# Late shared-expert phase: which DMA queue issues the transposing loads of the hidden rows, and the ACT loop around them

A Trainium2 kernel in raw Bass, reviewed for correctness before it was run.

## The reference

~~~python
import numpy as np
import jax
import jax.numpy as jnp
def _softmax(x, axis=-1):
    return jax.nn.softmax(x, axis=axis)
def _gelu(x):
    return jax.nn.gelu(x, approximate=True)
def _silu(x):
    return jax.nn.silu(x)
def _sigmoid(x):
    return jax.nn.sigmoid(x)
def _layernorm(x, axis=-1, eps=1e-05):
    m = jnp.mean(x, axis=axis, keepdims=True)
    v = jnp.var(x, axis=axis, keepdims=True)
    return (x - m) / jnp.sqrt(v + eps)
def _scatter_add(tgt, idx, src, axis=0):
    return tgt.at[idx].add(src)
def _segment_sum(src, seg, n):
    return jax.ops.segment_sum(src, seg, n)
kernel_name = 'mk_xattn_ffn_d1_seqx_r4_061976'
def setup_inputs(seed: int=0):
    np.random.seed(seed)
    _w = jnp.asarray
    def _rec_inputs():
        import jax
        import jax.numpy as jnp
        _rk = jax.random.key(seed)
        x = 7.22e-05 + 1 * jax.random.normal(jax.random.fold_in(_rk, 1), (8, 256, 512), jnp.float32)
        _lenS = 256 - jax.random.randint(jax.random.fold_in(_rk, 7), (8,), 0, max(1, 256 // 4) + 1, jnp.int32)
        _lenS2 = 256 - jax.random.randint(jax.random.fold_in(_rk, 8), (8,), 0, max(1, 256 // 4) + 1, jnp.int32)
        _ctx_2048P = jax.random.normal(jax.random.fold_in(_rk, 11), (8, 16, 512), jnp.float32)
        _ctx_2048c = jax.random.dirichlet(jax.random.fold_in(_rk, 511), 0.3 * jnp.ones((16,), jnp.float32), (8, 256))
        _ctx_2048t = jnp.einsum('bsk,bkd->bsd', _ctx_2048c, _ctx_2048P)
        _ctx_2048t = _ctx_2048t * jax.lax.rsqrt(jnp.mean(jnp.square(_ctx_2048t)) + 1e-12) * 0.953939
        ctx_2048 = 4.13588e-05 + 0.999923 * (_ctx_2048t + 0.3 * jax.random.normal(jax.random.fold_in(_rk, 611), (8, 256, 512), jnp.float32))
        return (x, ctx_2048)
    x, ctx_2048 = _rec_inputs()
    def _L0_xattn_setup():
        import jax, jax.numpy as jnp
        import numpy as np
        import math
        EMBED = 512
        HEADS = 32
        GROUPS = 8
        GROUP_HEADS = HEADS // GROUPS
        HEAD_DIM = EMBED // HEADS
        B, S = (4, 256)
        key = jax.random.key(seed)
        ks = jax.random.split(key, 8)
        sc = 0.02
        return {'q': jax.random.normal(ks[0], (B, S, EMBED), jnp.float32), 'k': jax.random.normal(ks[1], (B, S, EMBED), jnp.float32), 'v': jax.random.normal(ks[2], (B, S, EMBED), jnp.float32), 'Wq': jax.random.normal(ks[3], (EMBED, EMBED), jnp.float32) * sc, 'Wk': jax.random.normal(ks[4], (GROUPS * HEAD_DIM, EMBED), jnp.float32) * sc, 'Wv': jax.random.normal(ks[5], (GROUPS * HEAD_DIM, EMBED), jnp.float32) * sc, 'Wfc': jax.random.normal(ks[6], (EMBED, EMBED), jnp.float32) * sc, 'bfc': jnp.zeros((EMBED,), jnp.float32)}
    _L0_xattn_all = _L0_xattn_setup()
    _L0_xattn_in = {k: v for k, v in _L0_xattn_all.items() if k in ('Wq', 'Wk', 'Wv', 'Wfc', 'bfc')}
    del _L0_xattn_all
    def _L0_ffn_setup():
        import jax, jax.numpy as jnp
        import numpy as np
        N_EXPERTS = 8
        TOP_K = 2
        N_GROUP = 4
        TOPK_GROUP = 2
        ROUTED_SCALE = 1.0
        def _group_limited_topk(scores):
            T, N = scores.shape
            E = N // N_GROUP
            group_scores = scores.reshape(T, N_GROUP, E).max(axis=-1)
            _, gidx = jax.lax.top_k(group_scores, TOPK_GROUP)
            gmask = jax.nn.one_hot(gidx, N_GROUP, dtype=scores.dtype).sum(1)
            smask = jnp.repeat(gmask, E, axis=1)
            masked = jnp.where(smask > 0, scores, jnp.zeros((), scores.dtype))
            topk_w, topk_i = jax.lax.top_k(masked, TOP_K)
            return (topk_w, topk_i)
        key = jax.random.key(seed)
        ks = jax.random.split(key, 8)
        B, S, H, F, FS, N = (2, 256, 512, 352, 704, N_EXPERTS)
        std = jnp.float32(0.02)
        return {'hidden_states': jax.random.normal(ks[0], (B, S, H), jnp.float32), 'gate_weight': jax.random.normal(ks[1], (N, H), jnp.float32) * std, 'gate_w': jax.random.normal(ks[2], (N, F, H), jnp.float32) * std, 'up_w': jax.random.normal(ks[3], (N, F, H), jnp.float32) * std, 'down_w': jax.random.normal(ks[4], (N, H, F), jnp.float32) * std, 'sh_gate_w': jax.random.normal(ks[5], (FS, H), jnp.float32) * std, 'sh_up_w': jax.random.normal(ks[6], (FS, H), jnp.float32) * std, 'sh_down_w': jax.random.normal(ks[7], (H, FS), jnp.float32) * std}
    _L0_ffn_all = _L0_ffn_setup()
    _L0_ffn_in = {k: v for k, v in _L0_ffn_all.items() if k in ('gate_weight', 'gate_w', 'up_w', 'down_w', 'sh_gate_w', 'sh_up_w', 'sh_down_w')}
    del _L0_ffn_all
    return {'x': x, 'ctx_2048': ctx_2048, 'L0_xattn_Wq': _L0_xattn_in['Wq'], 'L0_xattn_Wk': _L0_xattn_in['Wk'], 'L0_xattn_Wv': _L0_xattn_in['Wv'], 'L0_xattn_Wfc': _L0_xattn_in['Wfc'], 'L0_xattn_bfc': _L0_xattn_in['bfc'], 'L0_ffn_gate_weight': _L0_ffn_in['gate_weight'], 'L0_ffn_gate_w': _L0_ffn_in['gate_w'], 'L0_ffn_up_w': _L0_ffn_in['up_w'], 'L0_ffn_down_w': _L0_ffn_in['down_w'], 'L0_ffn_sh_gate_w': _L0_ffn_in['sh_gate_w'], 'L0_ffn_sh_up_w': _L0_ffn_in['sh_up_w'], 'L0_ffn_sh_down_w': _L0_ffn_in['sh_down_w']}
def reference(x, ctx_2048, L0_xattn_Wq, L0_xattn_Wk, L0_xattn_Wv, L0_xattn_Wfc, L0_xattn_bfc, L0_ffn_gate_weight, L0_ffn_gate_w, L0_ffn_up_w, L0_ffn_down_w, L0_ffn_sh_gate_w, L0_ffn_sh_up_w, L0_ffn_sh_down_w):
    import jax
    import jax.numpy as jnp
    def _L0_xattn_ref(q, k, v, Wq, Wk, Wv, Wfc, bfc):
        import jax, jax.numpy as jnp
        import numpy as np
        import math
        EMBED = 512
        HEADS = 32
        GROUPS = 8
        GROUP_HEADS = HEADS // GROUPS
        HEAD_DIM = EMBED // HEADS
        B, S = (4, 256)
        N, S_, _ = q.shape
        qh = (q @ Wq.T).reshape(N, S_, HEADS, HEAD_DIM).transpose(0, 2, 1, 3)
        kh = (k @ Wk.T).reshape(N, S_, GROUPS, HEAD_DIM).transpose(0, 2, 1, 3)
        vh = (v @ Wv.T).reshape(N, S_, GROUPS, HEAD_DIM).transpose(0, 2, 1, 3)
        kh = jnp.repeat(kh, GROUP_HEADS, axis=1)
        vh = jnp.repeat(vh, GROUP_HEADS, axis=1)
        score = jnp.einsum('bhqd,bhkd->bhqk', qh, kh) / math.sqrt(HEAD_DIM)
        attn = jax.nn.softmax(score, axis=-1)
        out = jnp.einsum('bhqk,bhkd->bhqd', attn, vh)
        out = out.transpose(0, 2, 1, 3).reshape(N, S_, EMBED)
        return out @ Wfc.T + bfc
    def _L0_ffn_ref(hidden_states, gate_weight, gate_w, up_w, down_w, sh_gate_w, sh_up_w, sh_down_w):
        import jax, jax.numpy as jnp
        import numpy as np
        N_EXPERTS = 8
        TOP_K = 2
        N_GROUP = 4
        TOPK_GROUP = 2
        ROUTED_SCALE = 1.0
        def _group_limited_topk(scores):
            T, N = scores.shape
            E = N // N_GROUP
            group_scores = scores.reshape(T, N_GROUP, E).max(axis=-1)
            _, gidx = jax.lax.top_k(group_scores, TOPK_GROUP)
            gmask = jax.nn.one_hot(gidx, N_GROUP, dtype=scores.dtype).sum(1)
            smask = jnp.repeat(gmask, E, axis=1)
            masked = jnp.where(smask > 0, scores, jnp.zeros((), scores.dtype))
            topk_w, topk_i = jax.lax.top_k(masked, TOP_K)
            return (topk_w, topk_i)
        B, S, H = hidden_states.shape
        h = hidden_states.reshape(-1, H)
        logits = h.astype(jnp.float32) @ gate_weight.astype(jnp.float32).T
        scores = jax.nn.softmax(logits, axis=-1)
        topk_w, topk_i = _group_limited_topk(scores)
        topk_w = (topk_w * ROUTED_SCALE).astype(h.dtype)
        wmat = (jax.nn.one_hot(topk_i, N_EXPERTS, dtype=topk_w.dtype) * topk_w[..., None]).sum(axis=1)
        g = jnp.einsum('th,nfh->ntf', h, gate_w)
        u = jnp.einsum('th,nfh->ntf', h, up_w)
        e = jnp.einsum('ntf,nhf->nth', jax.nn.silu(g) * u, down_w)
        routed = jnp.einsum('nth,tn->th', e, wmat)
        sg = h @ sh_gate_w.T
        su = h @ sh_up_w.T
        shared = jax.nn.silu(sg) * su @ sh_down_w.T
        return (routed + shared).reshape(B, S, H)
    x = x + _L0_xattn_ref(_layernorm(x, axis=-1), ctx_2048, ctx_2048, L0_xattn_Wq, L0_xattn_Wk, L0_xattn_Wv, L0_xattn_Wfc, L0_xattn_bfc)
    x = x + _L0_ffn_ref(_layernorm(x, axis=-1), L0_ffn_gate_weight, L0_ffn_gate_w, L0_ffn_up_w, L0_ffn_down_w, L0_ffn_sh_gate_w, L0_ffn_sh_up_w, L0_ffn_sh_down_w)
    return x
_drawn_inputs = setup_inputs
def setup_inputs(seed=0):
    import zlib
    import numpy as np
    out = dict(_drawn_inputs(seed))
    spreads = {'L0_xattn_bfc': (0.0, 0.1)}
    factors = {'L0_xattn_Wq': 7.54,
     'L0_xattn_Wk': 7.594,
     'L0_ffn_gate_weight': 5.648,
     'L0_ffn_gate_w': 4.899,
     'L0_ffn_up_w': 4.799,
     'L0_ffn_down_w': 4.803,
     'L0_ffn_sh_gate_w': 4.299,
     'L0_ffn_sh_up_w': 4.216,
     'L0_ffn_sh_down_w': 4.208}
    for name, (base, spread) in spreads.items():
        noise = np.random.default_rng([zlib.crc32(name.encode()), seed]).standard_normal(out[name].shape)
        drawn = base * np.exp(spread * noise) if base else spread * noise
        out[name] = jnp.asarray(drawn.astype(out[name].dtype))
    for name, factor in factors.items():
        out[name] = (out[name] * factor).astype(out[name].dtype)
    return out
~~~

## The kernel before

This version passed the check below.

Parts that the change does not touch are left out, as marked.

~~~python
from contextlib import ExitStack
import concourse.bass as bass
from concourse import mybir
F32 = mybir.dt.float32
BF16 = mybir.dt.bfloat16
I32 = mybir.dt.int32
F16 = mybir.dt.float16
ALU = mybir.AluOpType
ACT = mybir.ActivationFunctionType
AX = mybir.AxisListType
P = 128
D = 512
KD = D // P
BATCH, SEQ = 8, 256
T = BATCH * SEQ
TILES = T // P
HEADS, GROUPS, HD = 32, 8, 16
HPG = HEADS // GROUPS
SCALE = HD ** -0.5
EPS = 1e-5
NE, F = 8, 352
SH = 2
FT = [(0, 128), (128, 128), (256, 96)]
GU_W = KD * 2 * F
HALF = GU_W // 2
CUTS = 2 * (NE + SH)
X_SCALE = 1024.0
TOP_EXP = 14
NF = len(FT)
FP = NF * P
DN_W = NF * D
ROOT_BITS = float(0x5F3759DF + (15 << 23))
SLOTS = 2 * T // P + NE - 1
BLOCKS, BT = 4, 512
TPB = BT // P
KQ = 1 + KD
PARTS_Q = (0, 0, 1)
PARTS_K = (0, 1, 0)
STACK = len(PARTS_Q) * HD
ROWS = STACK + 2
SIDES, SIDE = 2, P // 2
MG, HH, UB = 2, 2, BT // SEQ
UG = MG * UB
UNITS = BLOCKS * KD
NM = 2 * SIDES * MG * HH * UB
XT_BANKS = (6, 7, 1, 2)
Q_BANKS = ((1, 2, 3, 4),) * 3 + ((2, 3, 4, 2),)
ONE = 2.0 ** 15
Q_CUT = 2.0 ** -20
K_TOP = 11
FILLS = 4
VW = 32
FREE = 16
HELD = 5
CUTS_P2 = CUTS - 2 * HELD
EARLY = TILES // 2
CUT_W = 8
PA, PB, PC = SH * EARLY, SLOTS, SH * (TILES - EARLY)
def build(nc, x, ctxT, wqT, wkvT, wfcT, bfc, gwT, wgu, wdn, out):
    def dram(name, shape, dt=F32):
        return nc.dram_tensor(name, shape, dt, kind="Internal").ap()
    q_parts = dram("q_parts", (2, KD, BLOCKS, P, BT), F16)
    k_parts = dram("k_parts", (2, BLOCKS, P, BT), F16)
    attn_dram = dram("attn_dram", (TILES, P, D))
    xb_dram = dram("xb_dram", (TILES, P, D))
    x2_dram = dram("x2_dram", (TILES, P, D))
    xn2_rows = dram("xn2_rows", (T, D))
    xn2_dram = xn2_rows.rearrange("(t p) d -> t p d", p=P)
    xnT_dram = dram("xnT_dram", (TILES, P, 2 * D), F16)
    slot_y = dram("slot_y", (SLOTS * P, D))
    x_blocks = x.rearrange("(n a p) d -> n p a d", a=TPB, p=P)
# ... lines 72 to 74 left out
    with ExitStack() as ctx:
        def sb(name, shape, dt=F32):
            return ctx.enter_context(nc.sbuf_tensor("sb_" + name, shape, dt))
        def sem(name):
            return ctx.enter_context(nc.semaphore(name))
        psum = ctx.enter_context(nc.psum_tensor("psum", [P, 8 * 512], F32))
# ... lines 81 to 85 left out
        def words(at, n):
            return weights[:, at:at + n]
        weights16 = weights[:].bitcast(F16)
        def dn_raw(slot):
            return words(DN0 + slot * DN_W, DN_W)
# ... lines 91 to 99 left out
        at = 0
        q_st = [words(at + s * q_words, q_words).bitcast(F16).rearrange("p (g h t) -> p g h t", g=MG, h=HH) for s in range(4)]
        at += 4 * q_words
        probs = [words(at + s * p_words, p_words).rearrange("p (k n) -> p k n", k=2) for s in range(2)]
# ... lines 104 to 109 left out
        KV_0 = at
        k_st = [words(at + s * k_words, k_words).bitcast(F16).rearrange("p (g t) -> p g t", g=MG) for s in range(4)]
        at += 4 * k_words
        assert at <= P3_0
        x_in = [words(at + s * TPB * D, TPB * D).rearrange("p (a d) -> p a d", a=TPB) for s in range(3)]
        at += 3 * TPB * D
        xnT = [words(at + s * KD * BT, KD * BT).bitcast(F16).rearrange("p (s k t) -> p s k t", s=2, k=KD) for s in range(2)]
        at += 2 * KD * BT
        cxT = [words(at + s * KD * BT, KD * BT).rearrange("p (k t) -> p k t", k=KD) for s in range(2)]
# ... lines 119 to 125 left out
        wq_words = words(at, KD * D)
        wq16 = wq_words.bitcast(F16).rearrange("p (s k n) -> p s k n", s=2, k=KD)
        at += KD * D
        parts = [words(at + s * BT, BT).bitcast(F16).rearrange("p (s t) -> p s t", s=2) for s in range(3)]
        at += 3 * BT
        max_stage = [words(at + s * HALF, HALF) for s in range(4)]
# ... lines 132 to 201 left out
        WQ = BLOCKS
        w_max_first = small(136 + P, P)[0:NE + SH]
        nm = [rows[0:NM, 4 * D + s * P:4 * D + (s + 1) * P].bitcast(F16)
              .rearrange("p (s t) -> p s t", s=2) for s in range(2)]
        MXT = 2 * P
        res_in, x2_sb, xn2_sb = [row(0), row(1)], [row(2), row(3)], [row(4), row(5)]
        lnT = [row(6), row(7)]
        xb_sb = lnT
        ln16 = [zero_row[:].bitcast(F16), ln16_sb[:].bitcast(F16)]
        w_max_rows = row(6)[0:NE + SH, 0:P]
        tok_in, xT, mid, late = [row(0), row(1)], [row(2), row(3)], [row(4), row(5)], [row(6), row(7)]
        slot_in = late
        first_xT = [a.bitcast(F16) for a in a_in[0:2]]
        xT = [x.bitcast(F16) for x in xT]
        late_xT = [x.bitcast(F16) for x in tok_in]
        x16 = late_xT
        gather_1, gather_2, res_out = [[words((TILES * j + q) * D, D) for q in range(TILES)] for j in range(3)]
        cmp_a = rows[:, 4 * D:6 * D]
        cmp_b = rows[:, 6 * D:8 * D]
        h_sb = [sb(f"h{i}", [P, FP]) for i in range(2)]
        h16 = [h[:].bitcast(F16).rearrange("p (s f) -> p s f", s=2) for h in h_sb]
        silu_out = [h[:].rearrange("p (s f) -> p s f", s=2)[:, :, 0:F // 2] for h in h_sb]
        def two_parts(bank_):
            return bank_[:, 0:F].rearrange("p (s f) -> p s f", s=2)
        hT = [sb(f"hT{i}", [P, 2, NF, P], F16) for i in range(2)]
        route = sb("route", [P, 3, TILES, NE])
        logits, score, pos = route[:, 0], route[:, 1], route[:, 2]
        ident16 = tri[:].bitcast(F16)[:, 0:P]
        tile_inv = route[:].rearrange("p a t e -> p (a t e)")[:, 0:(SLOTS + 1) * NE]
        wsel = sb("wsel", [P, TILES, NE])
# ... lines 232 to 245 left out
        spare = ones[:]
        lane_iota, tok_id = spare[:, 0:P // 2].bitcast(F16), spare[:, P // 2:P // 2 + TILES]
        slot_tok = sb("slot_tok", [P, SLOTS], I32)
        reverse = sb("reverse", [P, NE])
        lane_i = grank[:].rearrange("p t g -> p (t g)")[:, 0:2 * TILES].bitcast(I32)
        slot_lane = gmax[:].rearrange("p t g -> p (t g)")[:, 0:2 * TILES]
        slot_block = gmax[:].rearrange("p t g -> p (t g)")[:, 2 * TILES:4 * TILES]
        lane_hot = rows[:, 4 * D:8 * D].bitcast(F16).rearrange("p (n l) -> p n l", l=P)
        block_tok = [a.bitcast(F16)[:, 0:TILES * SLOTS].rearrange("p (t m) -> p t m", m=SLOTS)
                     for a in (zero_row[:], ln16_sb[:])]
        gu_off = sb("gu_off", [P, SLOTS + 1], I32)
# ... lines 257 to 261 left out
        h_raw, h_square, h_factor, h_rooted = sem("h_raw"), sem("h_square"), sem("h_factor"), sem("h_rooted")
        y_factor, h_high, h_cut = sem("y_factor"), sem("h_high"), sem("h_cut")
        hT_ld = [sem(f"hT_ld{s}") for s in range(2)]
        consts = sem("consts")
        step = sem("step")
# ... lines 267 to 311 left out
        SX_SEEN = MAX_SEEN + 16 * EARLY // 2
        base_st = [sem(f"base_st{s}") for s in range(2)]
        g_ready, u_ready, sil_done = sem("g_ready"), sem("u_ready"), sem("sil_done")
        dn_done, y_evac = sem("dn_done"), sem("y_evac")
        slot_ld = [sem(f"slot_ld{s}") for s in range(2)]
        xt_ready, xt_evac = sem("xt_ready"), sem("xt_evac")
# ... lines 318 to 322 left out
        out_st, OUT_SEEN = x_ld + [w_q], (32, 16, 16, 0)
        B0, C0 = PA, PA + PB
        GU_BANKS = [(0, 1), (2, 3)]
        Y_BANKS = [4, 5]
        last_hT = [bank[6 + a].bitcast(F16)[:, 0:FP].rearrange("p (j t) -> p j t", j=NF) for a in range(2)]
        XT_BANK, FIRST_ROWS = 7, 4
        TOTAL = PA + PB + PC
        def early_done(m):
            return 2 * m if m < 3 else 2 * m - 1
        def late_done(m):
            return 2 * m + 1 if m < 2 else 2 * m + 2
        def shared_inv(c):
            return w_inv[:, NE + c:NE + c + 1]
        block = ctx.enter_context(nc.Block())
        @block.sync
        def _(sp):
# ... lines 339 to 491 left out
            for t in range(TILES - 2, TILES):
# ... lines 493 to 497 left out
                store_xn2(t, t % 2)
            def h_rows(w):
                s = w % 2
                sp.wait_ge(h_cut, w + 1)
                if w >= 2:
                    sp.wait_ge(dn_done, w - 1)
                sp.dma_start(hT[s][:].rearrange("p a j t -> p (a j) t"), h_sb[s][:].bitcast(F16),
                             transpose=True).then_inc(hT_ld[s], 16)
            store_lnT(TILES - 2, 0)
            h_rows(0)
            store_lnT(TILES - 1, 1)
            for s in range(2):
# ... lines 510 to 521 left out
            for w in range(B0):
# ... lines 523 to 528 left out
                if w > 0:
                    h_rows(w)
                if w == 1:
                    for s in range(2):
# ... lines 533 to 536 left out
                    sp.wait_ge(gu_cut_v, HELD)
                    sp.wait_ge(fc_ready, TILES)
                    sp.wait_ge(xb_done, TILES)
                if w == 6:
                    sp.wait_ge(u_ready, 4)
                if 1 <= w < 8:
                    load_down(w - 1)
                if w == 2 * (EARLY - 3) + 1:
                    sp.wait_ge(table_ready, 1)
                    load_down(NE - 1)
                if w >= 5 and c == 1 and t < EARLY:
                    sp.wait_ge(base_st[t % 2], 16 * ((t - 2) // 2 + 1))
                    load_res_x2(t, t % 2)
            def load_late(m, s):
                sp.dma_start(late_xT[s], tile_of(xnT_dram, m + EARLY)).then_inc(lx_ld[s], 16)
            def store_slots(n, s):
                sp.wait_ge(y_evac, B0 + 1 + n)
                sp.dma_start(tile_of(slot_y_tiles, n), mid[s]).then_inc(y_st[s], 16)
            def load_res(t, q):
                sp.dma_start(res_out[q], tile_of(x2_dram, t)).then_inc(cx2_ld[q % 4], 16)
            def store_out(t, done, q):
                sp.wait_ge(out_done, done + 1)
                sp.dma_start(tile_of(out_tiles, t), gather_2[q]).then_inc(out_st[q % 4], 16)
            def slot_rows(m, s):
                sp.wait_ge(xt_ready, m + 1)
                sp.wait_ge(u_ready, B0 + m - 1)
                sp.dma_start(xT[s].rearrange("p (k t) -> p k t", t=P), x16[s], transpose=True).then_inc(sx_ld[s], 16)
            for w in range(B0, C0):
                if w == B0:
                    store_base(EARLY - 2, 0)
                h_rows(w)
                if w == B0 + 1:
                    store_base(EARLY - 1, 1)
                if w >= B0 + 2:
                    store_slots(w - B0 - 2, w % 2)
                m = w - B0 + 3
                if FIRST_ROWS <= m < SLOTS:
                    slot_rows(m, m % 2)
                if m == SLOTS + 1:
                    for s in range(2):
                        sp.wait_ge(sx_ld[s], SX_SEEN + 16 * len(range(FIRST_ROWS + s, SLOTS, 2)))
                        load_late(s, s)
            def store_pair(m, side):
                store_out(m + side * EARLY, late_done(m) if side else early_done(m), 2 * m + side)
            def load_pair(m, side):
                if m < EARLY:
                    load_res(m + side * EARLY, 2 * m + side)
            for w in range(C0, TOTAL):
                m, c = (w - C0) // 2, (w - C0) % 2
                if c == 0 and m >= 2:
                    store_pair(m - 2, 1)
                    if m < EARLY - 1:
                        load_pair(m, 1)
                if c == 1 and m + 2 < EARLY:
                    sp.wait_ge(u_ready, w + 1)
                    load_late(m + 2, m % 2)
                if c == 1 and 1 <= m < EARLY - 1:
                    side_m = m - 1 if m < 3 else m
                    store_pair(side_m, 0)
                    load_pair(side_m + 2, 0)
                if w < TOTAL - 1:
                    h_rows(w)
                if c == 0 and m == EARLY - 1:
                    load_pair(m, 1)
                if c == 0 and m == 3:
                    store_pair(2, 0)
                    load_pair(4, 0)
                if m == 0:
                    store_slots(w - B0 - 2, w % 2)
                    if c == 1:
                        for first in range(2):
                            for side in range(2):
                                load_pair(first, side)
            store_pair(EARLY - 1, 0)
            store_pair(EARLY - 2, 1)
            sp.wait_ge(y_evac, TOTAL)
            sp.dma_start(tile_of(out_tiles, TILES - 1), gather_2[TILES - 1]).then_inc(out_st[3], 16)
            for q in range(4):
                sp.wait_ge(out_st[q], OUT_SEEN[q] + 16 * EARLY // 2)
        @block.gpsimd
        def _(pool):
            def select(out_, pattern, op, base_, mult_):
                nc.gpsimd.affine_select(out=out_, in_=out_, compare_op=op, fill=0.0, base=base_,
                                        pattern=pattern, channel_multiplier=mult_).then_inc(pstep, 1)
            for s in range(2):
                nc.gpsimd.memset(h_sb[s][:], 0.0)
            nc.gpsimd.memset(zero_row[:], 0.0).then_inc(consts, 1)
            nc.gpsimd.memset(ident[:], 1.0)
            nc.gpsimd.memset(tri[:], 1.0)
            nc.gpsimd.memset(lower[:], 1.0)
            nc.gpsimd.memset(ones[:], 1.0).then_inc(pstep, 1)
            pool.wait_ge(pstep, 1)
            select(ident[:], [[-1, P]], ALU.is_equal, 0, 1)
            select(tri[:], [[1, P]], ALU.is_gt, 0, -1)
            select(lower[:], [[1, NE // 2], [-1, NE // 2]], ALU.is_gt, 0, 0)
            nc.gpsimd.iota(iota_f[:], [[1, SLOTS + 1]], base=0, channel_multiplier=0,
                           allow_small_or_imprecise_dtypes=True).then_inc(pstep, 1)
            pool.wait_ge(pstep, 5)
            nc.gpsimd.engine_nop().then_inc(consts, 1)
            for n in range(BLOCKS):
                nc.gpsimd.memset(v_res[n], 0.0).then_inc(v_ones, 1)
                pool.wait_ge(v_ones, 2 * n + 1)
                nc.gpsimd.memset(v_res[n][:, :, :, HD:HD + 1], 1.0).then_inc(v_ones, 1)
            pool.wait_ge(v_ones, 2 * BLOCKS)
            pool.wait_ge(ln_done, 2 * TPB)
            for s in range(4):
                for side in range(SIDES):
                    nc.gpsimd.memset(k_st[s][SIDE * side + SIDE // 2:SIDE * (side + 1)], ONE).then_inc(kones, 1)
            pool.wait_ge(kones, 4 * SIDES)
            for n in range(2, BLOCKS):
                pool.wait_ge(ln_scales, n - 1)
                for a in range(TPB):
                    nc.gpsimd.tensor_scalar(x_in[n % 3][:, a, :], x_in[n % 3][:, a, :], mvs[n % 2][:, a, 0:1],
                                            rstds[n % 2][:, a:a + 1], ALU.subtract, ALU.mult).then_inc(ln_pool, 1)
            cut_order = list(range(2 * HELD, CUTS)) + list(range(2 * HELD))
            def load_cut(c):
                h = cut_order[c]
                nc.gpsimd.dma_start(stage_p2[c % 2], wgu[h // 2, :, h % 2 * HALF:(h % 2 + 1) * HALF]).then_inc(gu_ld[c % 2], 16)
            def load_held(h):
                nc.gpsimd.dma_start(stage_p3[h % 3], wgu[h // 2, :, h % 2 * HALF:(h % 2 + 1) * HALF]).then_inc(gu_ld[h % 3], 16)
            def scaled_weights(c):
                return stage_p2[c % 2] if c < CUTS_P2 else stage_p3[(c - CUTS_P2) % 3], w_scale[:, cut_order[c] // 2:cut_order[c] // 2 + 1]
# ... lines 659 to 730 left out
            nc.gpsimd.iota(lane_iota, [[1, P]], base=0, channel_multiplier=0,
                           allow_small_or_imprecise_dtypes=True).then_inc(iotas, 1)
            nc.gpsimd.iota(tok_id, [[P, TILES]], base=0, channel_multiplier=1,
                           allow_small_or_imprecise_dtypes=True).then_inc(iotas, 1)
            def gather_slot(m):
                if m >= 2:
# ... lines 737 to 747 left out
            for q in range(2 * EARLY):
# ... lines 749 to 751 left out
                elif q > 0:
                    pool.wait_ge(u_ready, C0 + 2 + q)
                for to, idx in ((gather_1[q], p1_i), (gather_2[q], p2_i)):
                    nc.gpsimd.indirect_dma_start(
# ... lines 756 to 758 left out
        def _(act):
# ... lines 760 to 803 left out
            SQUARES = ((1, 1, 1, 1, 1), (2, 2, 0, 1, 0), (2, 1, 1, 1, 0), (2, 1, 1, 1, 0))
# ... lines 805 to 898 left out
            def silu(w, par, n, inv):
                act.wait_ge(g_ready, w + 1)
                if not (isinstance(w, int) and w < 2):
                    act.wait_ge(hT_ld[par], n * 16)
                nc.scalar.activation(silu_out[par], two_parts(bank[GU_BANKS[par][0]]), ACT.Silu, scale=inv).then_inc(sil_done, 1)
            def square(w, par):
                act.wait_ge(h_raw, w + 1)
                nc.scalar.activation(bank[GU_BANKS[par][0]][:, 0:F], bank[GU_BANKS[par][1]][:, 0:F], ACT.Square,
                                     accum_out=h_sum[:, par:par + 1]).then_inc(h_square, 1)
            def hidden_high(w, par):
                act.wait_ge(h_factor, w + 1)
                nc.scalar.activation(h16[par][:, 0, 0:F], bank[GU_BANKS[par][1]][:, 0:F], ACT.Copy,
                                     scale=h_scale[:, par:par + 1]).then_inc(h_high, 1)
            def cut_down(e):
                if e == 0:
                    act.wait_ge(dn_ld, 16 * (NE - 3))
                else:
                    act.wait_ge(dn_cut, SH + e)
                if e == 5:
                    act.wait_ge(dn_ld_late, 32)
                if e == NE - 1:
                    act.wait_ge(dn_ld_last, FC_SEEN + 48)
                dn_first(e, [dn_raw(e + 1)] if e < NE - 1 else [zero_row[:], ln16_sb[:], dn_tail[:]])
            def unit(w, par, n, inv, between=None):
                silu(w, par, n, inv)
                if between is not None:
                    between()
                square(w, par)
                hidden_high(w, par)
            gate_out(TILES - 3, 1)
            lnt_out(TILES - 2, 0, TILES // 2 - 1)
            silu(0, 0, 0, shared_inv(0))
            gate_out(TILES - 2, 0)
            square(0, 0)
            hidden_high(0, 0)
            lnt_out(TILES - 1, 1, TILES // 2 - 1)
            silu(1, 1, 0, shared_inv(1))
            gate_out(TILES - 1, 1)
            square(1, 1)
            hidden_high(1, 1)
            act.wait_ge(soft_in, 1 + SOFT_SEEN)
            nc.scalar.activation(score, score, ACT.Exp).then_inc(soft_exp, 1)
            assert TOTAL % 2 == 1 and B0 % 2 == 0 and C0 % 2 == 1
            for w in range(2, B0):
                unit(w, w % 2, w // 2, shared_inv(w % 2), None if w < CUT_W else lambda: cut_down(w - CUT_W))
            def routed_unit(j, par, n):
                unit(j + B0, par, n, inv_now[:, par, 0:1])
            def x_high(m, s, n, seen):
                act.wait_ge(slot_ld[s], n * 16 + 16)
                if seen is not None:
                    act.wait_ge(sx_ld[s], seen)
                nc.scalar.activation(x16[s][:, 0:D], slot_in[s], ACT.Copy, scale=X_SCALE).then_inc(x_cut_high, 1)
            routed_unit(0, 0, B0 // 2)
            for j in range(1, 3):
                routed_unit(j, j % 2, (B0 + j) // 2)
                m = j + 3
                act.wait_ge(base_st[m % 2], 16 * EARLY // 2)
                x_high(m, m % 2, m // 2, None)
            with act.Fori(0, (SLOTS - 7) // 2) as i:
                for r in range(2):
                    routed_unit(i * 2 + (3 + r), 1 - r, i + (B0 // 2 + 1 + r))
                    x_high(i * 2 + (6 + r), r, i + 3, i * 16 + (SX_SEEN + 16))
            m = SLOTS - 1
            routed_unit(m - 3, 1, (B0 + m - 3) // 2)
            x_high(m, 0, m // 2, SX_SEEN + 16 * ((m - FIRST_ROWS) // 2))
            for j in range(SLOTS - 3, SLOTS):
                routed_unit(j, j % 2, (B0 + j) // 2)
            with act.Fori(C0 // 2, (TOTAL - 1) // 2) as i:
                for par in range(2):
                    unit(i * 2 + (par + 1), 1 - par, i + par, shared_inv(par))
            act.wait_ge(dn_done, TOTAL - 2)
            act.wait_ge(xt_ready, SLOTS + 1)
            nc.scalar.copy(hT[0][:, 0, :, :], last_hT[0]).then_inc(h_high, 1)
        @block.tensor
        def _(pe):
            def project_k(n):
                if n > 0:
                    pe.wait_ge(rest_done, n * KQ + 1)
                    pe.wait_ge(c_ld[n % 2], 16 * ((n + 1) // 2))
                for k in range(KD):
                    if n == 0:
                        pe.wait_ge(c_first[k], 32)
                    mm = nc.tensor.matmul(bank[0], wkv_sb[:, k, 0:P], cxT[n % 2][:, k, :], start=(k == 0), stop=(k == KD - 1))
                mm.then_inc(kq_ready, 1)
            def project_v(n, a):
                for k in range(KD):
                    mm = nc.tensor.matmul(bank[5][:, a * P:(a + 1) * P], cxT[n % 2][:, k, a * P:(a + 1) * P],
                                          wkv_sb[:, k, P:2 * P], start=(k == 0), stop=(k == KD - 1))
                if a == TPB - 1:
                    mm.then_inc(v_ready, 1)
            def project_q(n, m, between=None):
                if n > 0:
                    pe.wait_ge(rest_done, n * KQ + Q_BANKS[n][m] + 1)
                else:
                    pe.wait_ge(wq_low, m + 1)
                if n == BLOCKS - 1 and m == KD - 1:
                    pe.wait_ge(rest_done, (n + 1) * KQ + 2)
                if n == BLOCKS - 1 and Q_BANKS[n][m] == 3:
                    pe.wait_ge(nm_done, 1)
                if Q_BANKS[n][m] == 4:
                    pe.wait_ge(kq_read, n + 2)
                for k in range(KD):
                    for i, (xp, wp) in enumerate(((0, 0), (0, 1), (1, 0))):
                        mm = nc.tensor.matmul(bank[Q_BANKS[n][m]], wq16[:, wp, k, m * P:(m + 1) * P], xnT[n % 2][:, xp, k, :],
                                              start=(k == 0 and i == 0), stop=(k == KD - 1 and i == 2))
                    if k == KD - 1:
                        mm.then_inc(kq_ready, 1)
                    if between is not None and k % 2 == 1:
                        between(k // 2)
            def top_transpose(c, at):
                nc.tensor.transpose(at[0:1, 0:P], kq_max[:, c:c + 1], ident[:]).then_inc(kq_t, 1)
            def top_back(i, at):
                pe.wait_ge(kq_row_done, i + 1)
                nc.tensor.transpose(at[:, P:P + 1], kq_row[i % 2], ident[0:1, 0:1]).then_inc(kq_tt, 1)
            def max_fill(v, s, j, qt, banks=(0, 2)):
                two = banks[0] != banks[1]
                if not (isinstance(v, int) and v == 0 and j == 0 and qt == 0):
                    pe.wait_ge(max_done, v * (2 * UG) + (2 * j + qt - (1 if two else 0)))
                g, b = j // UB, j % UB
                for side in reversed(range(SIDES)):
                    for h in range(HH):
                        lo, hi = SIDE * side, SIDE * side + STACK
                        mm = nc.tensor.matmul(bank[banks[qt] + side][:, h * SEQ:(h + 1) * SEQ],
                                              q_st[s][lo:hi, g, h, b * SEQ + qt * P:b * SEQ + (qt + 1) * P],
                                              k_st[s][lo:hi, g, b * SEQ:(b + 1) * SEQ], start=True, stop=True,
                                              tile_position=(lo, 0))
                mm.then_inc(max_ready, 1)
            def unit_ready(v, s, n):
                pe.wait_ge(st_ld[s], (n + 1) * (16 * 2 * SIDES * len(PARTS_Q)))
            def max_transpose(v, par, to):
                pe.wait_ge(max_done, v * (2 * UG) + 2 * UG)
# ... lines 1030 to 1080 left out
            def score_fill(G, f):
# ... lines 1082 to 1086 left out
                nc.tensor.matmul(bank[4 + side].rearrange("p (h t) -> p h t", h=HH),
                                 k_st[s][lo:hi, g, b * SEQ + kt * P:b * SEQ + (kt + 1) * P],
                                 q_st[s][lo:hi, g, :, b * SEQ:(b + 1) * SEQ], start=True, stop=True,
                                 tile_position=(lo, 0)).then_inc(st_ready, 1)
            def pv_part(G, kt):
# ... lines 1092 to 1160 left out
            LAST = UNITS * UG - 1
# ... lines 1162 to 1208 left out
            for t in range(2, 4):
# ... lines 1210 to 1214 left out
                if t == 3:
                    gate(0, 0)
            with pe.Fori(1, BLOCKS - 1) as i:
                for r in range(TPB):
                    ln_transpose(i * TPB + (r - 2), r % 2)
# ... lines 1220 to 1228 left out
            def gate_up(w, par, x_T, gu):
                if not (isinstance(w, int) and w < 2):
                    pe.wait_ge(h_cut, w - 1)
                for which, ready in ((0, g_ready), (1, u_ready)):
                    for k in range(KD):
# ... lines 1234 to 1238 left out
            def down(w, par, n, dn):
                pe.wait_ge(hT_ld[par], n * 16 + 16)
                if not (isinstance(w, int) and w < 2):
                    pe.wait_ge(y_evac, w - 1)
                for j in range(NF):
                    for n, (hp, wp) in enumerate(((0, 0), (0, 1), (1, 0))):
                        mm = nc.tensor.matmul(bank[Y_BANKS[par]][:], hT[par][:, hp, j, :], dn(wp, j),
                                              start=(j == 0 and n == 0), stop=(j == NF - 1 and n == 2))
                mm.then_inc(dn_done, 1)
            def shared_gu(c):
                def columns(part, k, which):
# ... lines 1250 to 1282 left out
            def count_tokens():
                pe.wait_ge(sel_done, 1)
                flat = sel[:].rearrange("p t e -> p (t e)")
                nc.tensor.matmul(bank[XT_BANK][:, 0:P], tri[:], flat, start=True, stop=True)
                nc.tensor.matmul(bank[XT_BANK][:, P:2 * P], ones[:], flat, start=True, stop=True).then_inc(pre_ready, 1)
            def fill_table():
                pe.wait_ge(hot_ready, 1)
# ... lines 1290 to 1337 left out
            slot_down(1, 1, 0)
            with pe.Fori(0, (SLOTS - 5) // 2) as i:
                for r in range(2):
                    slot_up(i * 2 + (4 + r), r, i)
# ... lines 1342 to 1345 left out
            def late_up(m, s, n, c):
                if c == 0:
                    pe.wait_ge(lx_ld[s], n * 16 + (16 + LX_SEEN[s]))
                gate_up(m * 2 + (C0 + c), (C0 + c) % 2, late_xT[s], shared_gu(c))
            def late_down(m, c):
                down(m * 2 + (C0 + c), (C0 + c) % 2, m + (C0 + c) // 2, shared_dn(c))
            late_up(0, 0, 0, 0)
            slot_down(SLOTS - 2, 1, (SLOTS - 2) // 2)
# ... lines 1354 to 1358 left out
            late_down(0, 1)
            with pe.Fori(1, (TILES - EARLY) // 2) as i:
                for r in range(2):
                    m = i * 2 + r
# ... lines 1363 to 1366 left out
            late_down(TILES - EARLY - 1, 0)
            pe.wait_ge(h_cut, TOTAL)
            for a in range(2):
                for j in range(NF):
                    tr = nc.tensor.transpose(last_hT[a][:, j, :], h16[0][:, a, j * P:(j + 1) * P], ident16)
            tr.then_inc(xt_ready, 1)
            pe.wait_ge(h_high, TOTAL + 1)
            pe.wait_ge(h_cut, TOTAL + 1)
            pe.wait_ge(y_evac, TOTAL - 2)
            for j in range(NF):
                for n, (hp, wp) in enumerate(((0, 0), (0, 1), (1, 0))):
                    mm = nc.tensor.matmul(bank[Y_BANKS[0]][:], hT[0][:, hp, j, :], shared_dn(1)(wp, j),
                                          start=(j == 0 and n == 0), stop=(j == NF - 1 and n == 2))
            mm.then_inc(dn_done, 1)
        @block.vector
        def _(dve):
# ... lines 1383 to 1435 left out
            def k_top(n):
                dve.wait_ge(kq_ready, KQ * n + 1)
                nc.vector.tensor_reduce(kq_max[:, n:n + 1], bank[0], AX.X, ALU.max,
                                        apply_absolute_value=True).then_inc(kq_max_done, 1)
            def top_of_all(i, at):
                dve.wait_ge(kq_t, i + 1)
# ... lines 1442 to 1545 left out
            def dn_abs_max(i):
                dve.wait_ge(ring_ld[i % 3], 16 * (i // 3 + 1))
                nc.vector.tensor_reduce(dn_max[:, i:i + 1], dn_raw(i % 3), AX.X, ALU.max,
                                        apply_absolute_value=True).then_inc(dn_max_done, 1)
            assert CUTS == KQ * BLOCKS
            link = chain(links)
# ... lines 1552 to 1649 left out
            def hidden_low(w, par):
                dve.wait_ge(h_high, w + 1)
                nc.vector.scalar_tensor_tensor(h16[par][:, 1, 0:F], bank[GU_BANKS[par][1]][:, 0:F], h_scale[:, par:par + 1],
                                               h16[par][:, 0, 0:F], ALU.mult, ALU.subtract).then_inc(h_cut, 1)
            def down_factor(w, par, inv, col, summed=None):
                dve.wait_ge(h_rooted, w + 1)
# ... lines 1656 to 1658 left out
            def add_down(w, par, col, to):
                dve.wait_ge(dn_done, w + 1)
                dve.wait_ge(y_factor, w + 1)
                nc.vector.scalar_tensor_tensor(to, bank[Y_BANKS[par]][:], y_scale[:, col:col + 1], to,
# ... lines 1663 to 1674 left out
            GR = NE // 2
# ... lines 1676 to 1808 left out
            def early_hidden(w):
                hidden(w, w % 2, shared_inv(w % 2))
                if w >= 3:
                    early_sum(w - 3)
# ... lines 1813 to 1889 left out
            def slot_result(m, s, n):
                dve.wait_ge(dn_done, m + (B0 + 1))
                dve.wait_ge(y_factor, m + (B0 + 1))
                dve.wait_ge(y_st[s], n * 16 + FREE)
# ... lines 1894 to 1928 left out
            x_low(5, 1)
            with dve.Fori(0, (SLOTS - 7) // 2) as i:
                for r in range(2):
                    slot_inv(i * 2 + (4 + r), r)
# ... lines 1933 to 1955 left out
            def late_sum(m, c):
# ... lines 1957 to 1959 left out
                else:
                    dve.wait_ge(y_evac, m * 2 + (C0 + 1))
                add_down(m * 2 + (C0 + c), (C0 + c) % 2, (C0 + c) % 2, res_out[q])
            def late_out(m):
                q, n, t = 2 * m + 1, m // 2, m + EARLY
                dve.wait_ge(y_evac, m * 2 + (C0 + 2))
                dve.wait_ge(gat_ld[q % 4], n * 32 + 32)
                nc.vector.scalar_tensor_tensor(res_out[q], gather_1[q], w1[:, t:t + 1], res_out[q],
# ... lines 1968 to 1971 left out
            def late_unit(m, c):
                hidden(m * 2 + (C0 + c), (C0 + c) % 2, shared_inv(c))
                hidden_factor(m * 2 + (C0 + c), (C0 + c) % 2)
            def late_low(m, c):
                hidden_low(m * 2 + (C0 + c), (C0 + c) % 2)
            def late_factor(m, c):
                par = (C0 + c) % 2
                down_factor(m * 2 + (C0 + c), par, shared_dn_inv(c), par, m * 2 + (C0 + c - 1))
            token_weights()
            nc.vector.tensor_copy(ident16, ident[:])
# ... lines 1982 to 1998 left out
            for m in range(2, EARLY):
# ... lines 2000 to 2006 left out
                if m == last:
                    early_out(last, 0)
                    hidden(m * 2 + (C0 + 1), (C0 + 1) % 2, shared_inv(1))
                    early_out(last, 1)
                    hidden_factor(m * 2 + (C0 + 1), (C0 + 1) % 2)
                else:
                    late_unit(m, 1)
# ... lines 2014 to 2018 left out
            dve.wait_ge(xt_ready, SLOTS + 1)
            nc.vector.tensor_copy(hT[0][:, 1, :, :], last_hT[1]).then_inc(h_cut, 1)
            m, q = last, TILES - 1
            dve.wait_ge(cx2_ld[q % 4], m // 2 * 16 + (16 + CX2_SEEN))
# ... lines 2023 to 2028 left out
            for c in range(2):
                if c == 1:
                    dve.wait_ge(y_evac, TOTAL - 1)
                add_down(TOTAL - 2 + c, (C0 + c) % 2, (C0 + c) % 2, gather_2[q])
def _inputs(x, ctx, Wq, Wk, Wv, Wfc, bfc, gate, gate_w, up_w, down_w, sh_gate, sh_up, sh_down):
    import numpy as np
    def contraction_first(w):
        return np.ascontiguousarray(w.T.reshape(KD, P, -1).transpose(1, 0, 2))
# ... lines 2037 to 2055 left out
def kernel(x, ctx_2048, L0_xattn_Wq, L0_xattn_Wk, L0_xattn_Wv, L0_xattn_Wfc, L0_xattn_bfc, L0_ffn_gate_weight,
           L0_ffn_gate_w, L0_ffn_up_w, L0_ffn_down_w, L0_ffn_sh_gate_w, L0_ffn_sh_up_w, L0_ffn_sh_down_w):
    import numpy as np
    import concourse.bacc as bacc
    from concourse.bass_utils import run_bass_kernel_spmd
    given = [np.asarray(a) for a in (x, ctx_2048, L0_xattn_Wq, L0_xattn_Wk, L0_xattn_Wv, L0_xattn_Wfc, L0_xattn_bfc,
# ... lines 2062 to 2065 left out
    args = [nc.dram_tensor(k, v.shape, mybir.dt.from_np(v.dtype), kind="ExternalInput").ap() for k, v in arrays.items()]
    out = nc.dram_tensor("out", (T, D), F32, kind="ExternalOutput").ap()
# ... lines 2068 to 2071 left out
~~~

## The change

In the last phase (units `w` = 55 to 70) the transposed copy of each hidden tile from `h_sb` to `hT` shared the SP queue with output stores and residual loads, and could sit behind a store waiting on `out_done`. The change takes `h_rows(w)` out of that SP loop and has ACT issue the same DMA itself, right after the unit that produces the tile, under the same two waits. The ACT loop is cut by one trip so that the last two units are plain Python. The final unit then skips the DMA, since PE transposes that tile itself.

~~~diff
--- before.py
+++ after.py
@@ -593,10 +593,8 @@
                 if c == 1 and 1 <= m < EARLY - 1:
                     side_m = m - 1 if m < 3 else m
                     store_pair(side_m, 0)
                     load_pair(side_m + 2, 0)
-                if w < TOTAL - 1:
-                    h_rows(w)
                 if c == 0 and m == EARLY - 1:
                     load_pair(m, 1)
                 if c == 0 and m == 3:
                     store_pair(2, 0)
@@ -962,11 +960,21 @@
             routed_unit(m - 3, 1, (B0 + m - 3) // 2)
             x_high(m, 0, m // 2, SX_SEEN + 16 * ((m - FIRST_ROWS) // 2))
             for j in range(SLOTS - 3, SLOTS):
                 routed_unit(j, j % 2, (B0 + j) // 2)
-            with act.Fori(C0 // 2, (TOTAL - 1) // 2) as i:
+            def late_rows(w, s):
+                act.wait_ge(h_cut, w + 1)
+                act.wait_ge(dn_done, w - 1)
+                act.dma_start(hT[s][:].rearrange("p a j t -> p (a j) t"), h_sb[s][:].bitcast(F16),
+                              transpose=True).then_inc(hT_ld[s], 16)
+            with act.Fori(C0 // 2, (TOTAL - 1) // 2 - 1) as i:
                 for par in range(2):
                     unit(i * 2 + (par + 1), 1 - par, i + par, shared_inv(par))
+                    late_rows(i * 2 + (par + 1), 1 - par)
+            for w in range(TOTAL - 2, TOTAL):
+                unit(w, w % 2, w // 2, shared_inv((w - C0) % 2))
+                if w < TOTAL - 1:
+                    late_rows(w, w % 2)
             act.wait_ge(dn_done, TOTAL - 2)
             act.wait_ge(xt_ready, SLOTS + 1)
             nc.scalar.copy(hT[0][:, 0, :, :], last_hT[0]).then_inc(h_high, 1)
         @block.tensor
~~~

## The check

The check is the build for the chip, then a run in the instruction-level simulator with its race detector on. The run must end, and the outputs must be finite and agree with the reference within bounds. The ways it can end:

A. it passes
B. a data race: two accesses to the same memory (SBUF, PSUM or DRAM) that nothing orders, a PSUM bank conflict among them
C. a semaphore race: a wait that different increments can meet, or an increment or clear that is not ordered with a wait and can change what the wait sees
D. deadlock or hang: instructions wait on each other for ever, whether the build finds the cycle, the simulator stops, or the run times out
E. NaN or inf turns up in an output or on the way
F. wrong values: finite, but they differ from the reference by more than the check allows
G. a read of memory that was never written or still holds another tile's data, or an access out of bounds
H. the build refuses the kernel: no space, an operand or instruction that the hardware rules do not allow, or a check of the builder such as low-precision accumulation
I. the chip stops the program with an error

## The review, before the run

Sizes: `B0` = 16, `SLOTS` = 39, `C0` = 55, `TOTAL` = 71.

**Trip counts.** The old ACT loop ran i = 27..34, so w = 55..70. The new one runs i = 27..33 (w = 55..68), then Python does 69 and 70. For w = 69 the arguments are parity 1, n = 34, `shared_inv(0)`; for w = 70 they are parity 0, n = 35, `shared_inv(1)`. The old formula gives the same. DMAs go out for 55..69, as SP's `w < TOTAL - 1` allowed.

**hT_ld counts.** SP now issues 0..54, so parity 1 has 27 loads and parity 0 has 28. `silu(55)` waits 27*16 and `silu(56)` waits 28*16, so ACT itself sees each SP load land before adding to that semaphore. PE's older waits are closed by `act.wait_ge(dn_done, w - 1)`. No wait can be met by the wrong increment.

**h_sb.** ACT writes the high half and DVE the low half. `h_cut >= w + 1` follows `hidden_low(w)`, which waited `h_high >= w + 1`, so both halves are complete before the DMA reads. The overwrite by `silu(w + 2)` still waits for `hT_ld`.

**hT.** `dn_done >= w - 1` means `down(w - 2)` has finished reading the buffer. The final ACT and DVE copies into `hT[0]` keep their waits.

**Deadlock.** ACT now blocks before `silu(w + 1)`.
- The `dn_done` wait adds no new cycle. PE appears to run up(w), down(w-2), up(w+1) (`late_up(0, 0, 0, 0)` then `slot_down(SLOTS - 2, ...)`), and `silu(w + 1)` needs up(w+1) anyway.
- The `h_cut` wait needs DVE to run `hidden_low(w)` before `hidden(w + 1)`. Much of that order is omitted. The split into `late_unit` and `late_low` suggests sums of an earlier unit run between them, followed by the low half. Those sums need only earlier `late_rows`.
- Pool gather q, for q = 1 to 3, needs `u_ready >= C0 + 2 + q`. For early tile 1 (q = 2) that is up(58), which needs `h_cut >= 57`.

**SP without its old waits.**
- The first residual loads follow `store_slots(38)`, which waits `y_evac >= 55`. DVE evacuated the last routed result, so PE has finished the routed weights that `res_out` may overlay.
- Later loads on each `cx2_ld[q % 4]` follow the store of the tile four places earlier. For example, `load_pair(2, 1)` follows `store_pair(0, 1)`, and `load_pair(7, 1)` follows `store_pair(5, 1)`. That `out_done` wait proves the earlier load was consumed.
- `load_late` keeps `u_ready >= w + 1`; stores keep `out_done` or `y_evac`. Removing waits from SP cannot make SP hang.

**Build.** ACT may issue a transposing DMA. The access patterns are static and the dtype is unchanged at fp16. The loop carries six register-valued waits per unit, as many as the routed loop already has.

**Least trusted place: the handover between SP and ACT.** `h_rows(54)` on SP and `late_rows(55)` on ACT are transposes on two descriptor streams. `late_rows(55)` waits for down(53) and h_cut(55), and its own `silu` waits only for parity 1. No visible line makes it wait for load 54 to land.

The Trainium skill's "DMA: Bandwidth & Descriptors" says two transposing streams in flight together can silently corrupt both outputs, and asks for a wait on the full completion count. From 56 on the order is sound, because `silu(56)` waits for load 54.

The two tiles share no bytes, so a detector of memory accesses has nothing to report. One unit holds 24 gate/up and 9 down matmuls, about 5 µs, against an estimated 3 µs for the transpose, so the two probably do not overlap in time. A checker that models transpose exclusivity could still object. On silicon a wait on `hT_ld[0] >= 28 * 16` before `late_rows(55)` would be right.

Numerics are unchanged.

Chances: A 72%, B 10%, C 4%, D 8%, E 0.5%, F 2%, G 0.5%, H 2%, I 1%.

Forecast: A

## The result

The version failed with a data race.

~~~text
RaceCondition: Serialization hazard (transpose DMA then transpose DMA): the earlier instruction completes at semaphore $118 >= 448 and engine Activation has only waited for $118 >= 432 when the current instruction issues; two descriptor streams (different issuing engines or SWDGE queues) may have crossbar transposes in flight at the same time. On trn2 both complete with status ok while whole source rows can land in the wrong columns of both destinations. Make that engine wait for the value the earlier instruction completes at, its full completion count: a smaller count, or waiting only until the earlier instruction has issued, is not enough.
Earlier instruction:
I-1017 :  SP DmaTransposeAnt wait:S[dn_done]>=53 out=[dt.float16@sb_hT0_set:[[768, 128], [128, 6], [1, 128]]] in=[dt.float16@sb_h0_set:[[768, 128], [1, 768]]] tile_src_rows=16 tile_src_cols=128  update:S[hT_ld0]+=16
Current instruction:
I-3042 : ACT DmaTransposeAnt wait:S[dn_done]>=R[Activation_tmp_3027] out=[dt.float16@sb_hT1_set:[[768, 128], [128, 6], [1, 128]]] in=[dt.float16@sb_h1_set:[[768, 128], [1, 768]]] tile_src_rows=16 tile_src_cols=128  update:S[hT_ld1]+=16
~~~

## The repair

A later version passed the same check. Against the failing version:

~~~diff
--- before.py
+++ after.py
@@ -957,26 +957,24 @@
                     routed_unit(i * 2 + (3 + r), 1 - r, i + (B0 // 2 + 1 + r))
                     x_high(i * 2 + (6 + r), r, i + 3, i * 16 + (SX_SEEN + 16))
             m = SLOTS - 1
             routed_unit(m - 3, 1, (B0 + m - 3) // 2)
             x_high(m, 0, m // 2, SX_SEEN + 16 * ((m - FIRST_ROWS) // 2))
             for j in range(SLOTS - 3, SLOTS):
                 routed_unit(j, j % 2, (B0 + j) // 2)
             def late_rows(w, s):
                 act.wait_ge(h_cut, w + 1)
+                if w == C0:
+                    act.wait_ge(hT_ld[0], 16 * (C0 // 2 + 1))
                 act.wait_ge(dn_done, w - 1)
                 act.dma_start(hT[s][:].rearrange("p a j t -> p (a j) t"), h_sb[s][:].bitcast(F16),
                               transpose=True).then_inc(hT_ld[s], 16)
-            with act.Fori(C0 // 2, (TOTAL - 1) // 2 - 1) as i:
-                for par in range(2):
-                    unit(i * 2 + (par + 1), 1 - par, i + par, shared_inv(par))
-                    late_rows(i * 2 + (par + 1), 1 - par)
-            for w in range(TOTAL - 2, TOTAL):
+            for w in range(C0, TOTAL):
                 unit(w, w % 2, w // 2, shared_inv((w - C0) % 2))
                 if w < TOTAL - 1:
                     late_rows(w, w % 2)
             act.wait_ge(dn_done, TOTAL - 2)
             act.wait_ge(xt_ready, SLOTS + 1)
             nc.scalar.copy(hT[0][:, 0, :, :], last_hT[0]).then_inc(h_high, 1)
         @block.tensor
         def _(pe):
             def project_k(n):
~~~

## Which parts matter

Each of these was run through the same check:

- only the part of the repair at lines 966 to 966 (from `act.wait_ge(dn_done, w - 1)`) of the failing version: was refused by the build ("ValueError: Cannot take boolean of RuntimeValue at compile time! Try & or | instead /   line 2078, in kernel: build(nc, *args, out) /   line 756, in build: @block.scalar")
- only the part of the repair at lines 969 to 973 (from `with act.Fori(C0 // 2, (TOTAL - 1) // 2 - 1) as i:`) of the failing version: failed with a data race, as before

## Why

**The fault.** The change leaves two issuers of crossbar transposes and no wait at the seam between them. SP still runs `h_rows(w)` up to w = 54, the last trip of `for w in range(B0, C0)`, since `C0` = 55. ACT starts with `late_rows(55)`. Before the change all the loads `h_rows(0)` to `h_rows(69)` came from SP, which is one descriptor stream.

**The numbers in the message.**
- The earlier instruction waits for `dn_done` >= 53. `h_rows(w)` waits for `w - 1`, so w = 54 and the buffer is `hT[0]`.
- The even loads 0, 2, ..., 54 are 28 transfers of 16, so load 54 completes at `hT_ld[0]` = 448.
- The current instruction is ACT's transpose into `hT[1]`. ACT's last wait on `hT_ld[0]` was in `silu(54)`, reached through `routed_unit(38, 0, 27)`, for 27 * 16 = 432.
- The next one is in `silu(56)`, for 28 * 16 = 448. So the transpose that issues with only 432 seen is `late_rows(55)`, on the first trip (i = 27, `par` = 0).

The other waits on ACT's path do not carry load 54.
- `silu(55)` waits for `g_ready` >= 56, which up(55) supplies, and of the two load semaphores it waits on `hT_ld[1]` alone.
- `act.wait_ge(h_cut, w + 1)` asks for unit 55's low half.
- `act.wait_ge(dn_done, w - 1)` asks for 54, which `down(53)` supplies. `down(54)` is the one that needs `hT_ld[0]` >= 448, and it raises `dn_done` to 55, one more than ACT waits for.

So nothing visible orders load 54's completion, or even its issue, before ACT's first transpose.

**The repair.** The curing lines are `if w == C0:` with `act.wait_ge(hT_ld[0], 16 * (C0 // 2 + 1))`. With `C0` = 55 that is 16 * 28 = 448, the full completion count that the message asks for. This is real order: load 54 has landed before ACT issues, and no later SP transpose is visible. SP's `slot_rows` transposes come before it: SP waits for their `sx_ld` totals at w = 53, ahead of `h_rows(54)`. From w = 55 on, ACT is the only transposing stream in the code shown.

**The unrolling.** Replacing `act.Fori` by `for w in range(C0, TOTAL)` does not cure anything. Alone, it failed with the same race. It is there because the guard needs a Python integer: with the wait alone, the build refused `if w == C0`, since `w` was a RuntimeValue in the loop. The two parts appear to be needed together because of how the guard is written.

A smaller form may do: put the constant wait for 448 in `late_rows` without the `if`, and keep the loop. Later trips would already have passed 448. Not run.

**Not settled.** The message compares waits with completion counts. It does not show whether the two transposes overlapped in time in the simulated run, nor whether the values would have differed.

## On a chip

Harm is possible on a chip. The Trainium skill's "DMA: Bandwidth & Descriptors" reports, as measured on trn2, that transposes issued from SP and from ACT can corrupt both destinations when in flight together, with status ok and both semaphores full. Whether loads 54 and 55 of this kernel would overlap on silicon is not shown.

## The review in hindsight

The review named the cause and chose another letter. It singled out "the handover between SP and ACT", the pair `h_rows(54)` and `late_rows(55)`, the rule on transposing streams, and the exact wait `hT_ld[0] >= 28 * 16`. It then forecast A with 10% for B.

The step that went wrong is: "The two tiles share no bytes, so a detector of memory accesses has nothing to report." The forecast leaned on a detector that looks at shared bytes alone. The review did add that a checker that models transpose exclusivity could object, but gave that too little weight. The hazard here is a shared crossbar, and the check treats it as a race.

The second step was the estimate that the two "probably do not overlap in time". It set a unit's length against an assumed 3 µs transpose. It did not ask what bounds SP: unit 55 needs `load_late(0, 0)` through PE's wait on `lx_ld`, but after that load SP still has the wait on `sx_ld[1]`, `load_late(1, 1)` and the waits of `h_rows(54)` itself, and ACT has no visible wait that says SP has issued `h_rows(54)`. A guess at duration does not close a missing order.

The review had already found that `silu(55)` waits only on parity 1 and that the order is sound from `silu(56)` on. Setting 432 against 448 at the issue of `late_rows(55)` would have confirmed the missing order in numbers before any run.

## What to carry to other kernels

When a change moves some transposing DMAs from one issuing engine to another, find the last transpose on the old engine and the first on the new one. Before it issues, the new engine must be ordered after the full completion count of that transpose, by its own wait or through another engine that has waited for it, and no earlier one from the old engine may still be in flight, even if the tiles share no bytes. With semaphores split by parity, check the semaphore of the other buffer: a wait on the buffer's own parity says nothing of the load just before. A Python `if` that tests the value of a loop variable needs a loop that is unrolled in Python.
